# A change to a kernel

A Trainium2 kernel in Tile for eight cores. Each change is traced through the code before it is run; then its result is given, and at the end why.

## The reference

~~~python
import numpy as np
import jax
import jax.numpy as jnp
def _softmax(x, axis=-1):
    return jax.nn.softmax(x, axis=axis)
def _gelu(x):
    return jax.nn.gelu(x, approximate=True)
def _silu(x):
    return jax.nn.silu(x)
def _sigmoid(x):
    return jax.nn.sigmoid(x)
def _layernorm(x, axis=-1, eps=1e-05):
    m = jnp.mean(x, axis=axis, keepdims=True)
    v = jnp.var(x, axis=axis, keepdims=True)
    return (x - m) / jnp.sqrt(v + eps)
def _scatter_add(tgt, idx, src, axis=0):
    return tgt.at[idx].add(src)
def _segment_sum(src, seg, n):
    return jax.ops.segment_sum(src, seg, n)
kernel_name = 'mk_seq_postln_d1_jaxref_r8_4d3ddc'
def setup_float32(seed: int=0):
    np.random.seed(seed)
    _w = jnp.asarray
    def _L0_attn_setup():
        import jax, jax.numpy as jnp
        import numpy as np
        B, S, D_IN, D_OUT, H = (2, 256, 128, 128, 16)
        HD = D_OUT // H
        key = jax.random.key(0)
        ks = jax.random.split(key, 6)
        x = jax.random.normal(ks[0], (B, S, D_IN), jnp.float32)
        Wq = jax.random.normal(ks[1], (D_IN, D_OUT), jnp.float32) * 0.02
        Wk = jax.random.normal(ks[2], (D_IN, D_OUT), jnp.float32) * 0.02
        Wv = jax.random.normal(ks[3], (D_IN, D_OUT), jnp.float32) * 0.02
        Wo = jax.random.normal(ks[4], (D_OUT, D_OUT), jnp.float32) * 0.02
        bo = jax.random.normal(ks[5], (D_OUT,), jnp.float32) * 0.02
        return {'x': x, 'Wq': Wq, 'Wk': Wk, 'Wv': Wv, 'Wo': Wo, 'bo': bo}
    _L0_attn_in = _L0_attn_setup()
    def _L0_ffn_setup():
        import jax, jax.numpy as jnp
        import numpy as np
        B, N, D, E, MULT = (4, 256, 128, 8, 4)
        F = D * MULT
        def _top2_gate(xn, Wg):
            logits = jnp.einsum('bnd,ed->bne', xn, Wg)
            probs = jax.nn.softmax(logits, axis=-1)
            top1 = jnp.argmax(probs, axis=-1)
            t1v = jnp.take_along_axis(probs, top1[..., None], axis=-1)[..., 0]
            masked = jnp.where(jax.nn.one_hot(top1, probs.shape[-1], dtype=bool), -jnp.inf, probs)
            top2 = jnp.argmax(masked, axis=-1)
            t2v = jnp.take_along_axis(masked, top2[..., None], axis=-1)[..., 0]
            denom = t1v + t2v + 1e-09
            combine = jnp.stack([t1v / denom, t2v / denom], axis=-1)
            idx = jnp.stack([top1, top2], axis=-1)
            return (combine, idx)
        key = jax.random.key(0)
        ks = jax.random.split(key, 8)
        s_in = 1.0 / np.sqrt(D)
        s_hid = 1.0 / np.sqrt(F)
        return {'x': jax.random.normal(ks[0], (B, N, D), dtype=jnp.float32), 'gamma': jnp.ones((D,), dtype=jnp.float32), 'beta': jnp.zeros((D,), dtype=jnp.float32), 'Wg': jax.random.normal(ks[1], (E, D), dtype=jnp.float32) * s_in, 'W1': jax.random.normal(ks[2], (E, D, F), dtype=jnp.float32) * s_in, 'b1': jax.random.normal(ks[3], (E, F), dtype=jnp.float32) * 0.01, 'W2': jax.random.normal(ks[4], (E, F, D), dtype=jnp.float32) * s_hid, 'b2': jax.random.normal(ks[5], (E, D), dtype=jnp.float32) * 0.01}
    _L0_ffn_in = _L0_ffn_setup()
    _d = {'L0_attn_x': _L0_attn_in['x'], 'L0_attn_Wq': _L0_attn_in['Wq'], 'L0_attn_Wk': _L0_attn_in['Wk'], 'L0_attn_Wv': _L0_attn_in['Wv'], 'L0_attn_Wo': _L0_attn_in['Wo'], 'L0_attn_bo': _L0_attn_in['bo'], 'L0_ffn_gamma': _L0_ffn_in['gamma'], 'L0_ffn_beta': _L0_ffn_in['beta'], 'L0_ffn_Wg': _L0_ffn_in['Wg'], 'L0_ffn_W1': _L0_ffn_in['W1'], 'L0_ffn_b1': _L0_ffn_in['b1'], 'L0_ffn_W2': _L0_ffn_in['W2'], 'L0_ffn_b2': _L0_ffn_in['b2']}
    _x0 = _d['L0_attn_x']
    _d['L0_attn_x'] = jax.random.normal(jax.random.fold_in(jax.random.key(0), 1), (16, 512, 128), dtype=_x0.dtype)
    del _x0
    return _d
def reference_float32(L0_attn_x, L0_attn_Wq, L0_attn_Wk, L0_attn_Wv, L0_attn_Wo, L0_attn_bo, L0_ffn_gamma, L0_ffn_beta, L0_ffn_Wg, L0_ffn_W1, L0_ffn_b1, L0_ffn_W2, L0_ffn_b2):
    def _L0_attn_ref(x, Wq, Wk, Wv, Wo, bo):
        import jax, jax.numpy as jnp
        import numpy as np
        B, S, D_IN, D_OUT, H = (2, 256, 128, 128, 16)
        HD = D_OUT // H
        b, s, _ = x.shape
        def to_heads(t):
            return t.reshape(b, s, H, HD).transpose(0, 2, 1, 3)
        Q = to_heads(x @ Wq)
        K = to_heads(x @ Wk)
        V = to_heads(x @ Wv)
        scale = 1.0 / jnp.sqrt(jnp.asarray(HD, x.dtype))
        scores = jnp.einsum('bhqd,bhkd->bhqk', Q, K) * scale
        causal_mask = jnp.triu(jnp.ones((s, s), dtype=bool), k=1)
        scores = jnp.where(causal_mask, jnp.asarray(-1000000.0, scores.dtype), scores)
        weights = jax.nn.softmax(scores, axis=-1)
        attn = jnp.einsum('bhqk,bhkd->bhqd', weights, V)
        attn = attn.reshape(b, s, D_OUT)
        return attn @ Wo + bo
    def _L0_ffn_ref(x, gamma, beta, Wg, W1, b1, W2, b2):
        import jax, jax.numpy as jnp
        import numpy as np
        B, N, D, E, MULT = (4, 256, 128, 8, 4)
        F = D * MULT
        def _top2_gate(xn, Wg):
            logits = jnp.einsum('bnd,ed->bne', xn, Wg)
            probs = jax.nn.softmax(logits, axis=-1)
            top1 = jnp.argmax(probs, axis=-1)
            t1v = jnp.take_along_axis(probs, top1[..., None], axis=-1)[..., 0]
            masked = jnp.where(jax.nn.one_hot(top1, probs.shape[-1], dtype=bool), -jnp.inf, probs)
            top2 = jnp.argmax(masked, axis=-1)
            t2v = jnp.take_along_axis(masked, top2[..., None], axis=-1)[..., 0]
            denom = t1v + t2v + 1e-09
            combine = jnp.stack([t1v / denom, t2v / denom], axis=-1)
            idx = jnp.stack([top1, top2], axis=-1)
            return (combine, idx)
        residual = x
        mu = jnp.mean(x, axis=-1, keepdims=True)
        var = jnp.mean(jnp.square(x - mu), axis=-1, keepdims=True)
        xn = (x - mu) / jnp.sqrt(var + 1e-05) * gamma + beta
        combine, idx = _top2_gate(xn, Wg)
        n_expert = Wg.shape[0]
        onehot = jax.nn.one_hot(idx, n_expert, dtype=x.dtype)
        gates = jnp.einsum('bns,bnse->ebn', combine, onehot)
        def body(acc, params):
            w1, b1e, w2, b2e, g = params
            h = jax.nn.gelu(jnp.einsum('bnd,df->bnf', xn, w1) + b1e, approximate=True)
            y = jnp.einsum('bnf,fd->bnd', h, w2) + b2e
            return (acc + g[..., None] * y, None)
        out, _ = jax.lax.scan(body, jnp.zeros_like(x), (W1, b1, W2, b2, gates))
        return residual + out
    x = L0_attn_x
    x = _layernorm(x + _L0_attn_ref(x, L0_attn_Wq, L0_attn_Wk, L0_attn_Wv, L0_attn_Wo, L0_attn_bo), axis=-1)
    x = _layernorm(x + _L0_ffn_ref(x, L0_ffn_gamma, L0_ffn_beta, L0_ffn_Wg, L0_ffn_W1, L0_ffn_b1, L0_ffn_W2, L0_ffn_b2), axis=-1)
    return x
_drawn_inputs = setup_float32
def setup_float32(seed=0):
    import zlib
    import numpy as np
    out = dict(_drawn_inputs(seed))
    spreads = {'L0_ffn_gamma': (1.0, 0.2), 'L0_ffn_beta': (0.0, 0.1)}
    factors = {'L0_attn_Wq': 8.0,
     'L0_attn_Wk': 8.0,
     'L0_attn_Wv': 4.989,
     'L0_attn_Wo': 4.59,
     'L0_ffn_b1': 22.705,
     'L0_ffn_b2': 8.0}
    for name, (base, spread) in spreads.items():
        noise = np.random.default_rng([zlib.crc32(name.encode()), seed]).standard_normal(out[name].shape)
        drawn = base * np.exp(spread * noise) if base else spread * noise
        out[name] = jnp.asarray(drawn.astype(out[name].dtype))
    for name, factor in factors.items():
        out[name] = (out[name] * factor).astype(out[name].dtype)
    return out
def setup_inputs():
    return {k: jnp.asarray(v).astype(jnp.bfloat16) for k, v in setup_float32(0).items()}
def reference(**inputs):
    out = reference_float32(**{k: v.astype(jnp.float32) for k, v in inputs.items()})
    return jax.tree.map(lambda v: v.astype(jnp.bfloat16), out)
~~~

## The kernel

This version passes the check below. Lines that stand in the diff are not repeated here, as marked.

~~~python
import ml_dtypes
import numpy as np
import concourse.bass as bass
import concourse.tile as tile
from concourse import mybir
from concourse.libnrt import (
    PhysicalAddress,
    get_dma_mask_from_physical,
    logical_to_physical_core_id,
)
BF = mybir.dt.bfloat16
F32 = mybir.dt.float32
ALU = mybir.AluOpType
ACT = mybir.ActivationFunctionType
AX = mybir.AxisListType
ET = mybir.EngineType
_N_CORES = 8
EPS = 1e-5
NB, S, D = 2, 512, 128
H, HD = 16, 8
E, F = 8, 512
def input_shard_spec():
    return {"L0_attn_x": (("core_a", "core_b", "hbm"), None, None)}
def _const_tables():
    p = np.arange(128)
# ... lines 26 to 291 stand in the diff
~~~

## The check

Each version is built for the chip and then run in the instruction-level simulator with its race detector on. The run must end, and the outputs must be finite and agree with the reference within bounds. A version can fail by a data race, a semaphore race, a deadlock, NaN or inf, wrong values, a read of memory that it has not written, or a refusal by the build. The simulator fills memory that was never written with NaN and refuses most reads of bytes that still belong to an earlier tile. Tile gives a tile its slot at its first write; tiles of one tag take their slots in the order in which the code first writes them, while other ready work may be reordered; a deadlock over slots is found when the kernel is built. The race detector takes semaphore waits and drains, with what follows from them, as order. Queue order serves between TensorE's matmuls and transposes, except in the row-tile case below; on another engine it does not order a compute instruction's write after an earlier compute instruction's read, whatever the distance. It also counts as data races, when nothing orders them, two engines on one PSUM bank and 32-partition quadrant, reads included; two matmuls from different row tiles of one tiling mode into one bank and quadrant; and two Pool instructions in which different Q7 cores both read or both write the same 16 partitions, the cores being counted from each operand's start partition. A wait on an engine's compute instruction covers its earlier compute instructions. Most reads of SBUF or PSUM bytes last written under another tensor's name are refused, padding included.

## Change 1, to the kernel above

~~~diff
--- before.py
+++ after.py
@@ -26,266 +26,360 @@
     ident = np.eye(128, dtype=np.float32)
     maskv = (p[:, None] // 32 == np.arange(32)[None, :] // 8).astype(np.float32)
     tri = (np.arange(32)[None, :] >= p[:, None] % 32).astype(np.float32)
-    maskk = ((p[:, None] % 32) // 8 == np.arange(4)[None, :]).astype(np.float32)
-    bf = np.concatenate([ident, maskv, tri], axis=1).astype(ml_dtypes.bfloat16)
-    return bf, maskk.astype(np.float32)
+    maskk = np.repeat(((p[:, None] % 32) // 8 == np.arange(4)[None, :]), 32, axis=1).astype(np.float32)
+    return np.concatenate([ident, maskk, maskv, tri], axis=1).astype(ml_dtypes.bfloat16)
+UNITS = [[0]] + [[i, 16 - i] for i in range(1, 8)] + [[8]]
+STEPS = [(kbs, pr) for kbs in UNITS for pr in range(2)]
+SCALE = float(1.0 / np.sqrt(8.0))
 def kernel(tc: tile.TileContext, ins: dict, outs: list) -> None:
     nc = tc.nc
-    x = ins["L0_attn_x"]
-    out = outs[0]
-    cbf_np, maskk_np = _const_tables()
-    cbf_d = nc.inline_tensor(cbf_np, name="cbf")
-    maskk_d = nc.inline_tensor(maskk_np, name="maskk_c")
+    cbf_d = nc.inline_tensor(_const_tables(), name="cbf")
     from contextlib import ExitStack
     with ExitStack() as ctx:
-        const = ctx.enter_context(tc.sbuf_pool(name="const", bufs=1))
-        work = ctx.enter_context(tc.sbuf_pool(name="work", bufs=2))
-        ptp = ctx.enter_context(tc.sbuf_pool(name="ptp", bufs=4))
-        hp = ctx.enter_context(tc.sbuf_pool(name="hp", bufs=4))
-        ps_sc = ctx.enter_context(tc.psum_pool(name="ps_sc", bufs=2))
-        ps_nd = ctx.enter_context(tc.psum_pool(name="ps_nd", bufs=1))
-        ps_m = ctx.enter_context(tc.psum_pool(name="ps_m", bufs=2))
-        x_sb = [const.tile([128, 4, D], BF, name=f"x_sb{b}") for b in range(NB)]
-        cbf = const.tile([128, 192], BF, name="cbf_sb")
-        maskk = const.tile([128, 4], F32, name="maskk")
-        wq = const.tile([128, 128], BF, name="wq")
-        wk = const.tile([128, 128], BF, name="wk")
-        wv = const.tile([128, 128], BF, name="wv")
-        for b in range(NB):
-            nc.sync.dma_start(out=x_sb[b][:], in_=x[b].rearrange("(t p) d -> p t d", p=128))
-        nc.scalar.dma_start(out=cbf[:], in_=cbf_d[:])
-        nc.scalar.dma_start(out=maskk[:], in_=maskk_d[:])
-        nc.sync.dma_start(out=wk[:], in_=ins["L0_attn_Wk"][:])
-        nc.scalar.dma_start(out=wq[:], in_=ins["L0_attn_Wq"][:])
-        nc.sync.dma_start(out=wv[:], in_=ins["L0_attn_Wv"][:])
-        ident = cbf[:, 0:128]
-        maskv = cbf[:, 128:160]
-        tri = cbf[:, 160:192]
-        wo_big = const.tile([128, 16, 4, 128], BF, name="wo_big")
-        nc.gpsimd.memset(wo_big[:], 0.0)
-        wo_r = ins["L0_attn_Wo"].rearrange("(q d) n -> d q n", d=8)
-        for h in range(16):
-            g = h // 4
-            eng = nc.sync if h % 2 == 0 else nc.gpsimd
-            eng.dma_start(out=wo_big[8 * h:8 * h + 8, :, g, :], in_=wo_r)
-        bo_bc = const.tile([128, D], BF, name="bo_bc")
-        nc.gpsimd.dma_start(out=bo_bc[:], in_=ins["L0_attn_bo"][:].partition_broadcast(128))
-        gam = const.tile([128, 1], BF, name="gam")
-        bet = const.tile([128, 1], BF, name="bet")
-        nc.gpsimd.dma_start(out=gam[:], in_=ins["L0_ffn_gamma"][:].rearrange("(d o) -> d o", o=1))
-        nc.gpsimd.dma_start(out=bet[:], in_=ins["L0_ffn_beta"][:].rearrange("(d o) -> d o", o=1))
-        wg = const.tile([8, 128], BF, name="wg")
-        nc.gpsimd.dma_start(out=wg[:], in_=ins["L0_ffn_Wg"][:])
-        b1sb = const.tile([32, 128], BF, name="b1sb")
-        nc.gpsimd.dma_start(out=b1sb[:], in_=ins["L0_ffn_b1"].rearrange("e (c p) -> (e c) p", p=128))
-        b2sb = const.tile([8, 128], BF, name="b2sb")
-        nc.gpsimd.dma_start(out=b2sb[:], in_=ins["L0_ffn_b2"][:])
-        w1 = const.tile([128, E, F], BF, name="w1")
-        w2 = const.tile([128, E, 4, D], BF, name="w2")
-        for e in range(0, E, 2):
-            nc.sync.dma_start(out=w1[:, e:e + 2, :], in_=ins["L0_ffn_W1"][e:e + 2].rearrange("e d f -> d e f"))
-            nc.sync.dma_start(out=w2[:, e:e + 2], in_=ins["L0_ffn_W2"][e:e + 2].rearrange("e (c p) d -> p e c d", p=128))
-        ones = const.tile([128, 32], BF, name="ones")
-        nc.vector.tensor_copy(out=ones[:], in_=maskv)
-        xb = [const.tile([128, 4, D], F32, name=f"xb{b}") for b in range(NB)]
-        for b in range(NB):
-            nc.gpsimd.tensor_tensor(out=xb[b][:], in0=x_sb[b][:], in1=bo_bc[:].unsqueeze(1).to_broadcast([128, 4, D]), op=ALU.add)
-        nhalf = const.tile([128, 8], F32, name="nhalf")
-        nc.gpsimd.memset(nhalf[:], -0.5)
-        wgt = const.tile([128, 8], BF, name="wgt")
+        _body(tc, nc, ctx, ins, outs[0], cbf_d)
+def _body(tc, nc, ctx, ins, out, cbf_d):
+    x = ins["L0_attn_x"]
+    V, P, A, T = nc.vector, nc.gpsimd, nc.scalar, nc.tensor
+    const = ctx.enter_context(tc.sbuf_pool(name="const", bufs=1))
+    work = ctx.enter_context(tc.sbuf_pool(name="work", bufs=2))
+    ptp = ctx.enter_context(tc.sbuf_pool(name="ptp", bufs=6))
+    hp = ctx.enter_context(tc.sbuf_pool(name="hp", bufs=3))
+    drp = ctx.enter_context(tc.tile_pool(name="drp", bufs=2, space=bass.MemoryType.DRAM))
+    ps_sc = ctx.enter_context(tc.psum_pool(name="ps_sc", bufs=2))
+    ps_nd = ctx.enter_context(tc.psum_pool(name="ps_nd", bufs=1))
+    ps_m = ctx.enter_context(tc.psum_pool(name="ps_m", bufs=2))
+    ctx.enter_context(tc.manual_schedule())
+    x_sb = [const.tile([128, 4, D], BF, name=f"x_sb{b}") for b in range(NB)]
+    cbf = const.tile([128, 320], BF, name="cbf_sb")
+    wq = const.tile([128, 128], BF, name="wq")
+    wk = const.tile([128, 128], BF, name="wk")
+    wv = const.tile([128, 128], BF, name="wv")
+    wo = const.tile([128, 128], BF, name="wo")
+    nc.sync.dma_start(out=x_sb[0][:], in_=x[0].rearrange("(p t) d -> p t d", t=4))
+    A.dma_start(out=cbf[:], in_=cbf_d[:])
+    nc.sync.dma_start(out=wk[:], in_=ins["L0_attn_Wk"][:])
+    A.dma_start(out=wq[:], in_=ins["L0_attn_Wq"][:])
+    nc.sync.dma_start(out=wv[:], in_=ins["L0_attn_Wv"][:])
+    nc.sync.dma_start(out=x_sb[1][:], in_=x[1].rearrange("(p t) d -> p t d", t=4))
+    nc.sync.dma_start(out=wo[:], in_=ins["L0_attn_Wo"][:])
+    ident = cbf[:, 0:128]
+    maskk = cbf[:, 128:256].rearrange("p (j c) -> p j c", j=4)
+    maskv = cbf[:, 256:288]
+    tri = cbf[:, 288:320]
+    warm = const.tile([128, 1], F32, name="warm")
+    V.memset(warm[:], 0.0)
+    A.activation(warm[:], warm[:], ACT.Exp)
+    ones = const.tile([128, 32], BF, name="ones")
+    V.memset(ones[:], 1.0)
+    nhalf = const.tile([128, 8], F32, name="nhalf")
+    P.memset(nhalf[:], -0.5)
+    econst = const.tile([128, 32], F32, name="econst")
+    P.memset(econst[:], float(np.e))
+    bo_bc = const.tile([128, D], BF, name="bo_bc")
+    P.dma_start(out=bo_bc[:], in_=ins["L0_attn_bo"][:].partition_broadcast(128))
+    gam = const.tile([128, 1], BF, name="gam")
+    bet = const.tile([128, 1], BF, name="bet")
+    P.dma_start(out=gam[:], in_=ins["L0_ffn_gamma"][:].rearrange("(d o) -> d o", o=1))
+    P.dma_start(out=bet[:], in_=ins["L0_ffn_beta"][:].rearrange("(d o) -> d o", o=1))
+    wg = const.tile([8, 128], BF, name="wg")
+    P.dma_start(out=wg[:], in_=ins["L0_ffn_Wg"][:])
+    b1sb = const.tile([32, 128], BF, name="b1sb")
+    P.dma_start(out=b1sb[:], in_=ins["L0_ffn_b1"].rearrange("e (c p) -> (e c) p", p=128))
+    b2sb = const.tile([8, 128], BF, name="b2sb")
+    P.dma_start(out=b2sb[:], in_=ins["L0_ffn_b2"][:])
+    w1 = const.tile([128, E, F], BF, name="w1")
+    w2 = const.tile([128, E, 4, D], BF, name="w2")
+    for e in range(0, E, 2):
+        nc.sync.dma_start(out=w1[:, e:e + 2, :], in_=ins["L0_ffn_W1"][e:e + 2].rearrange("e d f -> d e f"))
+        nc.sync.dma_start(out=w2[:, e:e + 2], in_=ins["L0_ffn_W2"][e:e + 2].rearrange("e (c p) d -> p e c d", p=128))
+    xb = [const.tile([128, 4, D], F32, name=f"xb{b}") for b in range(NB)]
+    qt = [const.tile([128, S], BF, name=f"qt{b}") for b in range(NB)]
+    xt = [const.tile([128, S], BF, name=f"xt{b}") for b in range(NB)]
+    kbd = [const.tile([128, 16, 4, 32], BF, name=f"kbd{b}") for b in range(NB)]
+    vbd = [const.tile([128, 16, 4, 32], BF, name=f"vbd{b}") for b in range(NB)]
+    wgt = const.tile([128, 8], BF, name="wgt")
+    b1t = const.tile([128, 32], F32, name="b1t")
+    gt = [const.tile([128, 4, 8], F32, name=f"gt{b}") for b in range(NB)]
+    x2 = [const.tile([128, 4, D], F32, name=f"x2{b}") for b in range(NB)]
+    xnt = [const.tile([128, S], BF, name=f"xnt{b}") for b in range(NB)]
+    acc = [const.tile([128, 4, D], F32, name=f"acc{b}") for b in range(NB)]
+    attnT = [const.tile([128, 16, 32], BF, name=f"attnT{b}") for b in range(NB)]
+    mine = [const.tile([128, 4, D], BF, name=f"mine{b}") for b in range(NB)]
+    recv = [const.tile([128, _N_CORES, 4, D], BF, name=f"recv{b}") for b in range(NB)]
+    def prep_small():
         t = ps_m.tile([128, 512], BF, name="misc")
-        nc.tensor.transpose(t[:, 0:8], wg[:], ident[0:8, 0:8])
-        nc.tensor.transpose(t[:, 8:40], b1sb[:], ident[0:32, 0:32])
-        nc.vector.tensor_copy(out=wgt[:], in_=t[:, 0:8])
-        b1t = const.tile([128, 32], F32, name="b1t")
-        nc.vector.tensor_copy(out=b1t[:], in_=t[:, 8:40])
-        qt, kbd, vbd = [], [], []
-        for b in range(NB):
-            xt = work.tile([128, S], BF, name="xt")
-            t = ps_m.tile([128, 512], BF, name="misc")
-            for i in range(4):
-                nc.tensor.transpose(t[:, i * 128:(i + 1) * 128], x_sb[b][:, i, :], ident)
-            nc.vector.tensor_copy(out=xt[:], in_=t[:])
-            q = const.tile([128, S], BF, name=f"qt{b}")
-            t = ps_m.tile([128, 512], F32, name="misc")
-            nc.tensor.matmul(t[:], wq[:], xt[:], start=True, stop=True)
-            nc.vector.tensor_copy(out=q[:], in_=t[:])
-            kt = work.tile([128, S], BF, name="kt")
-            t = ps_m.tile([128, 512], F32, name="misc")
-            nc.tensor.matmul(t[:], wk[:], xt[:], start=True, stop=True)
-            nc.vector.tensor_copy(out=kt[:], in_=t[:])
-            kb_t = const.tile([128, 16, 4, 32], BF, name=f"kbd{b}")
+        T.transpose(t[:, 0:8], wg[:], ident[0:8, 0:8])
+        T.transpose(t[:, 8:40], b1sb[:], ident[0:32, 0:32])
+        V.tensor_copy(out=wgt[:], in_=t[:, 0:8])
+        V.tensor_copy(out=b1t[:], in_=t[:, 8:40])
+    def prep_xt(b):
+        t = ps_m.tile([128, 4, 128], BF, name="misc")
+        for i in range(4):
+            T.transpose(t[:, i], x_sb[b][:, i, :], ident)
+        V.tensor_copy(out=xt[b][:].rearrange("d (p t) -> d t p", t=4), in_=t[:])
+    ktp = {}
+    def prep_k(b):
+        ktp[b] = ps_m.tile([128, 16, 32], F32, name="misc")
+        T.matmul(ktp[b][:].rearrange("p k c -> p (k c)"), wk[:], xt[b][:], start=True, stop=True)
+    def prep_kbd(b, k4):
+        V.tensor_tensor(out=kbd[b][:, k4 * 4:k4 * 4 + 4], in0=ktp[b][:, k4 * 4:k4 * 4 + 4].unsqueeze(2).to_broadcast([128, 4, 4, 32]),
+                        in1=maskk.unsqueeze(1).to_broadcast([128, 4, 4, 32]), op=ALU.mult)
+    def prep_q(b, eng):
+        t = ps_m.tile([128, 512], F32, name="misc")
+        T.matmul(t[:], wq[:], xt[b][:], start=True, stop=True)
+        if eng is A:
+            A.copy(out=qt[b][:], in_=t[:])
+        else:
+            eng.tensor_copy(out=qt[b][:], in_=t[:])
+    def prep_v(b, k4):
+        t = ps_m.tile([128, 512], F32, name="misc")
+        for i in range(4):
+            kb = k4 * 4 + i
             for j in range(4):
-                nc.vector.tensor_scalar(kb_t[:, :, j, :], kt[:].rearrange("p (k c) -> p k c", c=32), maskk[:, j:j + 1], None, op0=ALU.mult)
-            v = const.tile([128, 16, 4, 32], BF, name=f"vbd{b}")
-            xt4 = work.tile([128, 16, 4, 32], BF, name="xt4")
-            for j in range(4):
-                nc.vector.tensor_copy(out=xt4[:, :, j, :], in_=xt[:].rearrange("p (k c) -> p k c", c=32))
-            for k4 in range(4):
-                t = ps_m.tile([128, 512], F32, name="misc")
-                for i in range(4):
-                    kb = k4 * 4 + i
-                    lhs = xt4[:, kb].rearrange("p j c -> p (j c)")
-                    nc.tensor.matmul(t[:, i * 128:(i + 1) * 128], lhs, wv[:], start=True, stop=True)
-                nc.vector.tensor_tensor(
-                    out=v[:, k4 * 4:k4 * 4 + 4].rearrange("p k g c -> p (k g) c"),
-                    in0=t[:].rearrange("p (a c) -> p a c", c=32),
-                    in1=maskv.unsqueeze(1).to_broadcast([128, 16, 32]), op=ALU.mult)
-            qt.append(q)
-            kbd.append(kb_t)
-            vbd.append(v)
-        units = [[0]] + [[i, 16 - i] for i in range(1, 8)] + [[8]]
-        scale = float(1.0 / np.sqrt(8.0))
-        last_exp = None
-        abds = []
-        for b in range(NB):
-            num = ps_nd.tile([128, S], F32, name="num")
-            den = ps_nd.tile([128, S], F32, name="den")
-            for u, kbs in enumerate(units):
-                w_tot = sum(512 - 32 * kb for kb in kbs)
-                for pr in range(2):
-                    sc = ps_sc.tile([128, 2, 512], F32, name="sc")
-                    pt = ptp.tile([128, 2, 512], BF, name="pt")
-                    c0 = 0
-                    for kb in kbs:
-                        w = 512 - 32 * kb
-                        for gi in range(2):
-                            g = pr * 2 + gi
-                            nc.tensor.matmul(sc[:, gi, c0:c0 + w],
-                                             kbd[b][32 * g:32 * g + 32, kb].rearrange("p j c -> p (j c)"),
-                                             qt[b][32 * g:32 * g + 32, 32 * kb:512],
-                                             start=True, stop=True)
-                        c0 += w
-                    last_exp = nc.scalar.activation(pt[:, :, 0:w_tot], sc[:, :, 0:w_tot], ACT.Exp, scale=scale)
-                    c0 = 0
-                    for kb in kbs:
-                        w = 512 - 32 * kb
-                        nc.vector.tensor_tensor(out=pt[:, :, c0:c0 + 32], in0=pt[:, :, c0:c0 + 32],
-                                                in1=tri.unsqueeze(1).to_broadcast([128, 2, 32]), op=ALU.mult)
-                        for gi in range(2):
-                            g = pr * 2 + gi
-                            first = kb == 0
-                            last = kb == 8
-                            nc.tensor.matmul(num[32 * g:32 * g + 32, 32 * kb:512], vbd[b][:, kb, g, :],
-                                             pt[:, gi, c0:c0 + w], start=first, stop=last, skip_group_check=True)
-                            nc.tensor.matmul(den[32 * g:32 * g + 32, 32 * kb:512], ones[:],
-                                             pt[:, gi, c0:c0 + w], start=first, stop=last, skip_group_check=True)
-                        c0 += w
-            rec = work.tile([128, S], F32, name="rec")
-            nc.vector.reciprocal(rec[:], den[:])
-            at = work.tile([128, S], BF, name="at")
-            nc.vector.tensor_tensor(out=at[:].rearrange("p (i q) -> p q i", i=16), in0=num[:].rearrange("p (q i) -> p q i", i=16),
-                                    in1=rec[:].rearrange("p (q i) -> p q i", i=16), op=ALU.mult)
-            abd = const.tile([128, 16, 4, 32], BF, name=f"abd{b}")
-            for j in range(4):
-                nc.vector.tensor_scalar(abd[:, :, j], at[:].rearrange("p (i q) -> p i q", i=16), maskk[:, j:j + 1], None, op0=ALU.mult)
-            abds.append(abd)
-        recv = const.tile([128, _N_CORES, NB, 4, D], BF, name="recv")
-        mine = const.tile([128, NB, 4, D], BF, name="mine")
-        for b in range(NB):
-            pj = ps_m.tile([128, 4, D], F32, name="misc")
-            for qi in range(16):
-                lhs = abds[b][:, qi].rearrange("p j q -> p (j q)")
-                nc.tensor.matmul(pj[:].rearrange("p t d -> p (t d)"), lhs,
-                                 wo_big[:, qi].rearrange("p g n -> p (g n)"), start=qi == 0, stop=qi == 15)
-            z = work.tile([128, 4, D], F32, name="z")
-            nc.vector.tensor_tensor(out=z[:], in0=pj[:], in1=xb[b][:], op=ALU.add)
-            st = work.tile([128, 4, 6], F32, name="st")
-            mv = work.tile([128, 4, 2], F32, name="mv")
-            for i in range(4):
-                nc.vector.bn_stats(st[:, i], z[:, i])
-                nc.vector.bn_aggr(mv[:, i], st[:, i])
-            vv = work.tile([128, 2, 4], F32, name="vv")
-            nc.vector.tensor_scalar(vv[:, 0], mv[:, :, 1], EPS, None, op0=ALU.add)
-            nc.vector.tensor_scalar(vv[:, 1], mv[:, :, 1], 1.0 + EPS, EPS * EPS, op0=ALU.mult, op1=ALU.add)
-            rr = work.tile([128, 2, 4], F32, name="rr")
-            nc.gpsimd.tensor_tensor(out=rr[:], in0=vv[:], in1=nhalf[:].rearrange("p (a c) -> p a c", a=2), op=ALU.pow)
-            r1x2 = work.tile([128, 4], F32, name="r1x2")
-            nc.vector.tensor_scalar(r1x2[:], rr[:, 0], 2.0, None, op0=ALU.mult)
-            xh = work.tile([128, 4, D], BF, name="xh")
-            x2 = work.tile([128, 4, D], F32, name="x2")
-            for i in range(4):
-                nc.vector.tensor_scalar(xh[:, i], z[:, i], mv[:, i, 0:1], rr[:, 1, i:i + 1], op0=ALU.subtract, op1=ALU.mult)
-                nc.vector.tensor_scalar(x2[:, i], z[:, i], mv[:, i, 0:1], r1x2[:, i:i + 1], op0=ALU.subtract, op1=ALU.mult)
-            t = ps_m.tile([128, 512], BF, name="misc")
-            for i in range(4):
-                nc.tensor.transpose(t[:, i * 128:(i + 1) * 128], xh[:, i, :], ident)
-            xnt = work.tile([128, S], BF, name="xnt")
-            nc.vector.tensor_scalar(xnt[:], t[:], gam[:], bet[:], op0=ALU.mult, op1=ALU.add)
-            lg = ps_m.tile([128, 4, 8], F32, name="misc")
-            for i in range(4):
-                nc.tensor.matmul(lg[:, i], xnt[:, i * 128:(i + 1) * 128], wgt[:], start=True, stop=True)
-            lgs = work.tile([128, 4, 8], F32, name="lgs")
-            nc.vector.tensor_copy(out=lgs[:], in_=lg[:])
-            m8 = work.tile([128, 4, 8], F32, name="m8")
-            for i in range(4):
-                nc.vector.max(m8[:, i], lgs[:, i])
-            ex = work.tile([128, 4, 8], F32, name="ex")
-            nc.vector.tensor_tensor(out=ex[:], in0=lgs[:], in1=m8[:, :, 0:1].to_broadcast([128, 4, 8]), op=ALU.subtract)
-            nc.scalar.activation(ex[:], ex[:], ACT.Exp)
-            zs = work.tile([128, 4], F32, name="zs")
-            nc.vector.tensor_reduce(zs[:], ex[:], axis=AX.X, op=ALU.add)
-            msk = work.tile([128, 4, 8], F32, name="msk")
-            nc.vector.tensor_tensor(out=msk[:], in0=lgs[:], in1=m8[:, :, 1:2].to_broadcast([128, 4, 8]), op=ALU.is_ge)
-            nc.vector.tensor_tensor(out=ex[:], in0=ex[:], in1=msk[:], op=ALU.mult)
-            ts = work.tile([128, 4], F32, name="ts")
-            nc.vector.tensor_reduce(ts[:], ex[:], axis=AX.X, op=ALU.add)
-            nc.vector.scalar_tensor_tensor(ts[:], zs[:], 1e-9, ts[:], op0=ALU.mult, op1=ALU.add)
-            nc.vector.reciprocal(ts[:], ts[:])
-            gt = work.tile([128, 4, 8], F32, name="gt")
-            nc.vector.tensor_tensor(out=gt[:], in0=ex[:], in1=ts[:].unsqueeze(2).to_broadcast([128, 4, 8]), op=ALU.mult)
-            gtb = work.tile([128, 4, 8], BF, name="gtb")
-            nc.vector.tensor_copy(out=gtb[:], in_=gt[:])
-            t = ps_m.tile([128, 512], BF, name="misc")
-            for i in range(4):
-                nc.tensor.transpose(t[0:8, i * 128:(i + 1) * 128], gtb[:, i, :], ident)
-            gtt = work.tile([8, S], BF, name="gtt")
-            nc.vector.tensor_copy(out=gtt[:], in_=t[0:8, :])
-            t = ps_m.tile([128, 4, D], F32, name="misc")
-            for i in range(4):
-                nc.tensor.matmul(t[:, i], gtt[:, i * 128:(i + 1) * 128], b2sb[:], start=True, stop=True)
-            acc = work.tile([128, 4, D], F32, name="acc")
-            nc.vector.tensor_tensor(out=acc[:], in0=t[:], in1=x2[:], op=ALU.add)
-            for e in range(E):
-                ht = hp.tile([128, 4, S], BF, name="ht")
-                for c in range(4):
-                    hps = ps_sc.tile([128, 2, 512], F32, name="sc")
-                    nc.tensor.matmul(hps[:, 0], w1[:, e, c * 128:(c + 1) * 128], xnt[:], start=True, stop=True)
-                    nc.scalar.activation(ht[:, c], hps[:, 0], ACT.Gelu_apprx_tanh, bias=b1t[:, e * 4 + c:e * 4 + c + 1])
-                y = ps_m.tile([128, 4, D], F32, name="misc")
-                for i in range(4):
-                    for c in range(4):
-                        nc.tensor.matmul(y[:, i], ht[:, c, i * 128:(i + 1) * 128], w2[:, e, c], start=c == 0, stop=c == 3)
-                for i in range(4):
-                    nc.vector.scalar_tensor_tensor(acc[:, i], y[:, i], gt[:, i, e:e + 1], acc[:, i], op0=ALU.mult, op1=ALU.add)
-            for i in range(4):
-                nc.vector.bn_stats(st[:, i], acc[:, i])
-                nc.vector.bn_aggr(mv[:, i], st[:, i])
-            v3 = work.tile([128, 4], F32, name="v3")
-            nc.vector.tensor_scalar(v3[:], mv[:, :, 1], EPS, None, op0=ALU.add)
-            r3 = work.tile([128, 4], F32, name="r3")
-            nc.gpsimd.tensor_tensor(out=r3[:], in0=v3[:], in1=nhalf[:, 0:4], op=ALU.pow)
-            for i in range(4):
-                nc.vector.tensor_scalar(mine[:, b, i], acc[:, i], mv[:, i, 0:1], r3[:, i:i + 1], op0=ALU.subtract, op1=ALU.mult)
-        with tc.collective(replica_groups=[list(range(8))], shared_outs=[recv[:]], sems=1) as cc:
-            recv_sem = cc.sems[0]
-            for arm in tc.SwitchCoreId(engines=[ET.Pool, ET.SP], n=128):
-                rank = arm.logical % 8
-                root = logical_to_physical_core_id(arm.logical - rank, arm.node_id_4)
-                ra = PhysicalAddress.from_phys(root, node_id=arm.node_id_4)
-                if rank != 0:
-                    mask = get_dma_mask_from_physical(arm.pa.phys, root)
-                    cc.remote_dma(recv[:, rank], mine[:], remote_sem=recv_sem, pid=ra.pnc,
-                                  routing_id=ra.rid, dma_engine_mask=mask)
-                else:
-                    cc.wait_entry_barrier(synchronizes=[recv[:]])
-                    total = 0
-                    for r in range(1, 8):
-                        src = logical_to_physical_core_id(arm.logical + r, arm.node_id_4)
-                        total += bin(get_dma_mask_from_physical(src, root)).count("1")
-                    cc.wait_inc(recv_sem, total, acquire=[recv[:]])
-                    o = out.rearrange("(r b) (t p) d -> r b p t d", b=NB, p=128)
-                    for r in range(8):
-                        for b in range(NB):
-                            src = mine[:, b] if r == 0 else recv[:, r, b]
-                            nc.sync.dma_start(out=o[r, b], in_=src)
+                T.matmul(t[32 * j:32 * j + 32, i * 128:(i + 1) * 128], xt[b][:, kb * 32:kb * 32 + 32], wv[:],
+                         start=True, stop=True, skip_group_check=True)
+        V.tensor_tensor(out=vbd[b][:, k4 * 4:k4 * 4 + 4].rearrange("p k g c -> p (k g) c"),
+                        in0=t[:].rearrange("p (a c) -> p a c", c=32),
+                        in1=maskv.unsqueeze(1).to_broadcast([128, 16, 32]), op=ALU.mult)
+    sct, ptt, ndt = {}, {}, {}
+    def wid(kbs):
+        return sum(512 - 32 * kb for kb in kbs)
+    def att_s(b, n):
+        kbs, pr = STEPS[n]
+        sc = ps_sc.tile([128, 2, 512], F32, name="sc")
+        c0 = 0
+        for kb in kbs:
+            w = 512 - 32 * kb
+            for gi in range(2):
+                g = pr * 2 + gi
+                T.matmul(sc[:, gi, c0:c0 + w], kbd[b][32 * g:32 * g + 32, kb].rearrange("p j c -> p (j c)"),
+                         qt[b][32 * g:32 * g + 32, 32 * kb:512], start=True, stop=True)
+            c0 += w
+        pt = ptp.tile([128, 2, 512], BF, name="pt")
+        A.activation(pt[:, :, 0:c0], sc[:, :, 0:c0], ACT.Exp, scale=SCALE)
+        c0 = 0
+        for kb in kbs:
+            V.tensor_tensor(out=pt[:, :, c0:c0 + 32], in0=pt[:, :, c0:c0 + 32],
+                            in1=tri.unsqueeze(1).to_broadcast([128, 2, 32]), op=ALU.mult)
+            c0 += 512 - 32 * kb
+        ptt[b, n] = pt
+    def att_pv(b, n):
+        kbs, pr = STEPS[n]
+        pt = ptt.pop((b, n))
+        if n == 0:
+            for i in range(2):
+                ndt[i] = ps_nd.tile([128, S], F32, name=f"nd{i}")
+        nd = ndt[pr]
+        c0 = 0
+        for kb in kbs:
+            w = 512 - 32 * kb
+            first, last = kb == 0, kb == 8
+            for dn in range(2):
+                for gi in range(2):
+                    o = ((dn ^ pr) * 64) + 32 * gi
+                    lhs = ones[:] if dn else vbd[b][:, kb, pr * 2 + gi, :]
+                    T.matmul(nd[o:o + 32, 32 * kb:512], lhs, pt[:, gi, c0:c0 + w],
+                             start=first, stop=last, skip_group_check=True)
+            c0 += w
+    rect, att_t, scr = {}, {}, {}
+    def att_norm(b, pr):
+        if pr == 0:
+            rect[b] = work.tile([128, S], F32, name="rec")
+            att_t[b] = work.tile([128, 16, 32], BF, name="at")
+            scr[b] = drp.tile([128, S], BF, name="scr")
+        nd = ndt[pr]
+        lo, ot = pr * 64, 64 - pr * 64
+        V.reciprocal(rect[b][lo:lo + 64], nd[ot:ot + 64, :])
+        V.tensor_tensor(out=att_t[b][lo:lo + 64].rearrange("p i q -> p q i"), in0=nd[lo:lo + 64].rearrange("p (q i) -> p q i", i=16),
+                        in1=rect[b][lo:lo + 64].rearrange("p (q i) -> p q i", i=16), op=ALU.mult)
+        nc.sync.dma_start(out=scr[b][lo:lo + 64, :], in_=att_t[b][lo:lo + 64].rearrange("p i q -> p (i q)"))
+    def att_shuffle(b):
+        src = scr[b][:].rearrange("(h d) (q c) -> d q h c", d=8, c=32)
+        for i in range(8):
+            nc.sync.dma_start(out=attnT[b][i::8], in_=src[i])
+    mvt = {}
+    def ffn_pre1(b):
+        pj = ps_m.tile([128, 4, D], F32, name="misc")
+        av = attnT[b][:].rearrange("p h c -> p (h c)")
+        for t in range(4):
+            T.matmul(pj[:, t], av[:, t::4], wo[:], start=True, stop=True)
+        z = work.tile([128, 4, D], F32, name="z")
+        V.tensor_tensor(out=z[:], in0=pj[:], in1=xb[b][:], op=ALU.add)
+        st = work.tile([128, 4, 6], F32, name="st")
+        mv = work.tile([128, 4, 2], F32, name="mv")
+        for i in range(4):
+            V.bn_stats(st[:, i], z[:, i])
+        for i in range(4):
+            V.bn_aggr(mv[:, i], st[:, i])
+        vv = work.tile([128, 2, 4], F32, name="vv")
+        V.tensor_scalar(vv[:, 0], mv[:, :, 1], EPS, None, op0=ALU.add)
+        V.tensor_scalar(vv[:, 1], mv[:, :, 1], 1.0 + EPS, EPS * EPS, op0=ALU.mult, op1=ALU.add)
+        rr = work.tile([128, 2, 4], F32, name="rr")
+        P.tensor_tensor(out=rr[:], in0=vv[:], in1=nhalf[:].rearrange("p (a c) -> p a c", a=2), op=ALU.pow)
+        mvt[b] = (z, mv, rr)
+    def ffn_pre2(b):
+        z, mv, rr = mvt[b]
+        xh = work.tile([128, 4, D], BF, name="xh")
+        r1x2 = work.tile([128, 4], F32, name="r1x2")
+        for i in range(4):
+            V.tensor_scalar(xh[:, i], z[:, i], mv[:, i, 0:1], rr[:, 1, i:i + 1], op0=ALU.subtract, op1=ALU.mult)
+        P.tensor_scalar(r1x2[:], rr[:, 0], 2.0, None, op0=ALU.mult)
+        for i in range(4):
+            P.tensor_scalar(x2[b][:, i], z[:, i], mv[:, i, 0:1], r1x2[:, i:i + 1], op0=ALU.subtract, op1=ALU.mult)
+        t = ps_m.tile([128, 512], BF, name="misc")
+        for i in range(4):
+            T.transpose(t[:, i * 128:(i + 1) * 128], xh[:, i, :], ident)
+        V.tensor_scalar(xnt[b][:], t[:], gam[:], bet[:], op0=ALU.mult, op1=ALU.add)
+        lg = ps_m.tile([128, 4, 8], F32, name="misc")
+        for i in range(4):
+            T.matmul(lg[:, i], xnt[b][:, i * 128:(i + 1) * 128], wgt[:], start=True, stop=True)
+        lgs = work.tile([128, 4, 8], F32, name="lgs")
+        V.tensor_copy(out=lgs[:], in_=lg[:])
+        m8 = work.tile([128, 4, 8], F32, name="m8")
+        for i in range(4):
+            V.max(m8[:, i], lgs[:, i])
+        ex = work.tile([128, 4, 8], F32, name="ex")
+        V.tensor_tensor(out=ex[:], in0=lgs[:], in1=m8[:, :, 0:1].to_broadcast([128, 4, 8]), op=ALU.subtract)
+        P.tensor_tensor(out=ex[:], in0=econst[:].rearrange("p (a c) -> p a c", a=4), in1=ex[:], op=ALU.pow)
+        msk = work.tile([128, 4, 8], F32, name="msk")
+        V.tensor_tensor(out=msk[:], in0=lgs[:], in1=m8[:, :, 1:2].to_broadcast([128, 4, 8]), op=ALU.is_ge)
+        mvt[b] = (ex, msk)
+    def ffn_pre3(b):
+        ex, msk = mvt[b]
+        zs = work.tile([128, 4], F32, name="zs")
+        V.tensor_reduce(zs[:], ex[:], axis=AX.X, op=ALU.add)
+        V.tensor_tensor(out=ex[:], in0=ex[:], in1=msk[:], op=ALU.mult)
+        ts = work.tile([128, 4], F32, name="ts")
+        V.tensor_reduce(ts[:], ex[:], axis=AX.X, op=ALU.add)
+        V.scalar_tensor_tensor(ts[:], zs[:], 1e-9, ts[:], op0=ALU.mult, op1=ALU.add)
+        V.reciprocal(ts[:], ts[:])
+        V.tensor_tensor(out=gt[b][:], in0=ex[:], in1=ts[:].unsqueeze(2).to_broadcast([128, 4, 8]), op=ALU.mult)
+        gtb = work.tile([128, 4, 8], BF, name="gtb")
+        V.tensor_copy(out=gtb[:], in_=gt[b][:])
+        t = ps_m.tile([128, 512], BF, name="misc")
+        for i in range(4):
+            T.transpose(t[0:8, i * 128:(i + 1) * 128], gtb[:, i, :], ident)
+        gtt = work.tile([8, S], BF, name="gtt")
+        V.tensor_copy(out=gtt[:], in_=t[0:8, :])
+        t = ps_m.tile([128, 4, D], F32, name="misc")
+        for i in range(4):
+            T.matmul(t[:, i], gtt[:, i * 128:(i + 1) * 128], b2sb[:], start=True, stop=True)
+        V.tensor_tensor(out=acc[b][:], in0=t[:], in1=x2[b][:], op=ALU.add)
+    htt = {}
+    def moe_up(b, e):
+        ht = hp.tile([128, 4, S], BF, name="ht")
+        for c2 in range(2):
+            hps = ps_sc.tile([128, 2, 512], F32, name="sc")
+            for k in range(2):
+                c = c2 * 2 + k
+                T.matmul(hps[:, k], w1[:, e, c * 128:(c + 1) * 128], xnt[b][:], start=True, stop=True)
+                A.activation(ht[:, c], hps[:, k], ACT.Gelu_apprx_tanh, bias=b1t[:, e * 4 + c:e * 4 + c + 1])
+        htt[b, e] = ht
+    def moe_down(b, e):
+        ht = htt.pop((b, e))
+        y = ps_nd.tile([128, 4, D], F32, name=f"nd{e % 2}")
+        for i in range(4):
+            for c in range(4):
+                T.matmul(y[:, i], ht[:, c, i * 128:(i + 1) * 128], w2[:, e, c], start=c == 0, stop=c == 3)
+        for i in range(4):
+            V.scalar_tensor_tensor(acc[b][:, i], y[:, i], gt[b][:, i, e:e + 1], acc[b][:, i], op0=ALU.mult, op1=ALU.add)
+    def final_ln(b):
+        st = work.tile([128, 4, 6], F32, name="st")
+        mv = work.tile([128, 4, 2], F32, name="mv")
+        for i in range(4):
+            V.bn_stats(st[:, i], acc[b][:, i])
+        for i in range(4):
+            V.bn_aggr(mv[:, i], st[:, i])
+        v3 = work.tile([128, 4], F32, name="v3")
+        V.tensor_scalar(v3[:], mv[:, :, 1], EPS, None, op0=ALU.add)
+        r3 = work.tile([128, 4], F32, name="r3")
+        P.tensor_tensor(out=r3[:], in0=v3[:], in1=nhalf[:, 0:4], op=ALU.pow)
+        for i in range(4):
+            V.tensor_scalar(mine[b][:, i], acc[b][:, i], mv[:, i, 0:1], r3[:, i:i + 1], op0=ALU.subtract, op1=ALU.mult)
+    def send(cc, b):
+        recv_sem = cc.sems[b]
+        for arm in tc.SwitchCoreId(engines=[ET.Pool, ET.SP], n=128):
+            rank = arm.logical % 8
+            root = logical_to_physical_core_id(arm.logical - rank, arm.node_id_4)
+            ra = PhysicalAddress.from_phys(root, node_id=arm.node_id_4)
+            if rank != 0:
+                mask = get_dma_mask_from_physical(arm.pa.phys, root)
+                cc.remote_dma(recv[b][:, rank], mine[b][:], remote_sem=recv_sem, pid=ra.pnc,
+                              routing_id=ra.rid, dma_engine_mask=mask)
+            else:
+                if b == 0:
+                    cc.wait_entry_barrier(synchronizes=[recv[0][:], recv[1][:]])
+                o = out.rearrange("(r b) (p t) d -> b p r (t d)", b=NB, t=4)[b]
+                nc.sync.dma_start(out=o[:, 0], in_=mine[b][:].rearrange("p t d -> p (t d)"))
+                total = 0
+                for r in range(1, 8):
+                    src = logical_to_physical_core_id(arm.logical + r, arm.node_id_4)
+                    total += bin(get_dma_mask_from_physical(src, root)).count("1")
+                cc.wait_inc(recv_sem, total, acquire=[recv[b][:]])
+                nc.sync.dma_start(out=o[:, 1:8], in_=recv[b][:, 1:8].rearrange("p r t d -> p r (t d)"))
+    prep_xt(0)
+    prep_k(0)
+    prep_kbd(0, 0)
+    prep_q(0, A)
+    fill = {}
+    def add(b, n, f):
+        fill.setdefault((b, n), []).append(f)
+    order = [0, 3, 1, 2]
+    for i, k4 in enumerate(order):
+        if i > 0:
+            add(0, i - 1, lambda k4=k4: prep_kbd(0, k4))
+        add(0, i, lambda k4=k4: prep_v(0, k4))
+    add(0, 5, prep_small)
+    add(0, 6, lambda: prep_xt(1))
+    add(0, 7, lambda: prep_k(1))
+    for i, k4 in enumerate(order):
+        add(0, 8 + i, lambda k4=k4: prep_kbd(1, k4))
+    add(0, 12, lambda: prep_q(1, V))
+    for i, k4 in enumerate(order):
+        add(0, 13 + i, lambda k4=k4: prep_v(1, k4))
+    add(1, 1, lambda: att_norm(0, 0))
+    add(1, 1, lambda: att_norm(0, 1))
+    add(1, 1, lambda: att_shuffle(0))
+    add(1, 10, lambda: ffn_pre1(0))
+    add(1, 12, lambda: ffn_pre2(0))
+    add(1, 15, lambda: ffn_pre3(0))
+    for b in range(NB):
+        P.tensor_tensor(out=xb[b][:], in0=x_sb[b][:], in1=bo_bc[:].unsqueeze(1).to_broadcast([128, 4, D]), op=ALU.add)
+    seq = [(b, n) for b in range(NB) for n in range(18)]
+    pv = []
+    for idx, (b, n) in enumerate(seq):
+        att_s(b, n)
+        pv.append((b, n))
+        for f in fill.get((b, n), []):
+            f()
+        lag = 2 if not (b == 1 and n < 5) else 4
+        while len(pv) > lag:
+            att_pv(*pv.pop(0))
+    while pv:
+        att_pv(*pv.pop(0))
+    moe_up(0, 0)
+    att_norm(1, 0)
+    att_norm(1, 1)
+    att_shuffle(1)
+    mseq = [(b, e) for b in range(NB) for e in range(E)]
+    def moe(i):
+        b, e = mseq[i]
+        if i + 1 < len(mseq):
+            moe_up(*mseq[i + 1])
+        moe_down(b, e)
+        if (b, e) == (0, 4):
+            ffn_pre1(1)
+        if (b, e) == (0, 5):
+            ffn_pre2(1)
+        if (b, e) == (0, 6):
+            ffn_pre3(1)
+        if (b, e) == (1, 1):
+            final_ln(0)
+    for i in range(14):
+        moe(i)
+    with tc.collective(replica_groups=[list(range(8))], shared_outs=[recv[0][:], recv[1][:]], sems=2) as cc:
+        send(cc, 0)
+        moe(14)
+        moe(15)
+        final_ln(1)
+        send(cc, 1)
~~~

### Trace

1. Hunks in the diff's order.
   - `maskk` widens to 128 bf16 columns inside `cbf`, now [128, 320].
   - The pools change: `ptp` 6, `hp` 3, a DRAM pool `drp`, and `manual_schedule`.
   - x is loaded as `(p t)`.
   - `prep_xt`, `prep_k`, `prep_kbd`, `prep_q` and `prep_v` share the tag `misc`. `ktp` stays alive across calls.
   - `att_s` and `att_pv` split the attention. `nd0`/`nd1` replace `num`/`den`.
   - `att_norm` and `att_shuffle` go through DRAM `scr` to `attnT`, and `wo` replaces `wo_big`.
   - `ffn_pre1..3`, `moe_up`, `moe_down` and `final_ln` are split. Softmax in the gate uses Pool `pow`.
   - `send` runs twice, on two semaphores.
   - The driver has `fill`, `seq`, the list `pv` and `lag`.

2. Constants. The columns are ident 0:128, maskk 128:256, maskv 256:288 and tri 288:320, and the concatenation is in that order. `maskk` repeated 32 times and viewed as j=4, c=32 gives (p%32)//8==j for every c. Each slice matches its table.

3. x order. `x_sb[p,t]` is row 4p+t. The transposes give t[d,i,p], and the copy writes `xt` at 4p+t, so `xt` is in natural order. `xb`, `pj[:, t]` from `av[:, t::4]`, and `out` with `(p t)` all use the same row map.

4. PSUM. `sc` takes 2 banks × 2, `nd0` and `nd1` take 2, `misc` takes 2: eight banks, which fit exactly. In `att_s` row tile g=2pr writes bank `sc[:,0]` and g=2pr+1 writes `sc[:,1]`. Do different row tiles meet in one bank? Step n+2 has the same pr as n, and 18 steps per batch keep the parity, so a slot keeps its row tiles. A reused slot also waits for the Exp that read it.

5. `prep_v` writes four column tiles, `t[32*j:32*j+32, ...]`, each with `start=True`. The Trainium skill's PSUM page says that the start flag clears bits, not data, over the bank and the quadrants written. Nothing accumulates later, so earlier columns stay. The mask then leaves V for head 4g+j on partitions 32j.

6. Slots of `misc`. `ktp[0]` lives from `prep_k(0)` through the kbd call at fill (0,2), while `prep_q(0)` and three `prep_v` tiles are made. Does that deadlock with two slots? Allocation takes from a free pool. xt's slot is freed and serves q, then v in turn, each consumed by its own copy before the next tile. For batch 1 no other `misc` tile falls between `prep_k(1)` and its last kbd. No cycle shows.

7. `att_pv` layout. pr=0: num at partitions 0 and 32, den at 64 and 96. pr=1: the reverse. kb=0 is first, covering columns 0:512 with `start`, and kb=8 is last, at steps 16 and 17. Widths: [0] gives 512, [1,15] gives 480+32=512, [8] gives 256, which fit `pt`.

8. Availability for batch 0. `att_s(0,2)` needs kb 1 and 15: `prep_kbd(0,3)` ran at (0,0). `att_pv(0,2)`, popped at (0,4), needs vbd group 3, made at (0,1). kb 4 and 12 come at step 8, with groups 1 made by then. All are written first.

9. The driver, run by hand. Each trip does `att_s`, `pv.append`, the fills, then `while len(pv) > lag`.
   - (0,0), (0,1): length 1, 2, no pop. (0,2): length 3 > 2, pops (0,0).
   - (0,9), a middle trip: pops (0,7).
   - (0,17): length 3, pops (0,15). Left: (0,16), (0,17).
   - (1,0): `lag` is 4 because `b == 1 and n < 5`. Length 3, no pop.
   - (1,1): length 4. The fills run now: `att_norm(0, 0)`, `att_norm(0, 1)`, `att_shuffle(0)`. Then 4 > 4 is false, so no pop.
   - (1,2): length 5, pops (0,16). (1,3): pops (0,17). (1,4): pops (1,0), which makes the new `nd` tiles.

10. Question: does anything make `att_norm(0, pr)` see steps 16 and 17? Those steps are `STEPS` with kbs [8]. Their matmuls are traced two trips after `V.reciprocal(rect[b][lo:lo + 64], nd[ot:ot + 64, :])`. Dependencies follow traced order, so the late matmuls become writes after the read and wait for it. Nothing re-reads `nd` afterwards: `rect`, `att_t` and `scr` are already taken, and (1,0) takes new tiles. `ndt` still holds batch 0's tiles at (1,1), so no KeyError or unwritten read arises. The `nd` columns were all written by kb=0, so the values are finite and den is positive.

11. Consequence. For batch 0 of every core, queries 256 to 511 lose keys 256 to 287 in both numerator and denominator. For queries 256 to 287 these include the query's own key. Size: q and k have deviation about 0.16·√128≈1.8, so scores have about 1.8²·√8/√8≈3.3. The softmax is peaked, and in roughly 6 to 12 per cent of (query, head) pairs the dominant key can fall in the lost block. V has deviation near 1.1 and Wo near 0.09 over 128 terms, so the projected change is a visible part of an attention term of order one half, and it can also flip expert choices. A quarter of the rows are affected by this.

12. Could it be refused earlier? The matmuls have `skip_group_check=True`, and the PSUM page says that a synchronised read of a partial sum is allowed. Batch 1's flush, `while pv: att_pv(...)`, precedes `att_norm(1, 0)`, so batch 1 is complete.

13. Shuffle. `at` holds [p, i, q] with query 16q+i. `attnT[d+8q, h, c]` takes head h, dim d, query 16c+q, which matches the reference's raw reshape: row 32h+s//16, column 8(s%16)+d. The DMA destination steps partitions in dim 0 only. `scr`'s two writes precede the reads, and Tile tracks the tile.

14. Operands. `V.tensor_tensor` in `att_norm` and the others take at most one PSUM input each. Pool touches only SBUF. `attnT` and `recv` are small beside 208 KiB. `ptp`'s 6 slots cover the 5 outstanding `pt`. `moe_down` reuses `nd0`/`nd1` after `att_norm(1, *)`.

15. `send`. One entry barrier at b=0 covers both `recv` tiles. Each batch waits on its own `cc.sems[b]` for its own total before reading `recv[b]`. No increments mix.

16. Weighing. The fault found is certain on every schedule: batch 0 is normalised before its last key block is accumulated. It orders cleanly and stays finite, so the forecast is that the run ends and the comparison fails. The remaining doubt is the width of the bounds.

Verdict before the run: it gives wrong values (chance of passing: 6 in 100).

### Result

The version gave wrong values.

~~~text
AssertionError: relative error 4.189601e-01 > 2e-2
assert 0.4189601188036172 < 0.02
~~~

## Why change 1 failed

Another version passed the same check. Against the failing version (the hunks that bear on the fault; 3 others are left out):

~~~diff
--- before.py
+++ after.py
@@ -318,28 +319,28 @@
                 cc.wait_inc(recv_sem, total, acquire=[recv[b][:]])
                 nc.sync.dma_start(out=o[:, 1:8], in_=recv[b][:, 1:8].rearrange("p r t d -> p r (t d)"))
     prep_xt(0)
-    prep_k(0)
-    prep_kbd(0, 0)
-    prep_q(0, A)
+    prep_k(0, A)
+    prep_q(0, V)
+    prep_kbd(0, 0, V)
     fill = {}
     def add(b, n, f):
         fill.setdefault((b, n), []).append(f)
     order = [0, 3, 1, 2]
     for i, k4 in enumerate(order):
         if i > 0:
-            add(0, i - 1, lambda k4=k4: prep_kbd(0, k4))
+            add(0, i - 1, lambda k4=k4: prep_kbd(0, k4, P))
         add(0, i, lambda k4=k4: prep_v(0, k4))
     add(0, 5, prep_small)
     add(0, 6, lambda: prep_xt(1))
-    add(0, 7, lambda: prep_k(1))
+    add(0, 7, lambda: prep_k(1, V))
     for i, k4 in enumerate(order):
-        add(0, 8 + i, lambda k4=k4: prep_kbd(1, k4))
+        add(0, 8 + i, lambda k4=k4: prep_kbd(1, k4, P))
     add(0, 12, lambda: prep_q(1, V))
     for i, k4 in enumerate(order):
         add(0, 13 + i, lambda k4=k4: prep_v(1, k4))
-    add(1, 1, lambda: att_norm(0, 0))
-    add(1, 1, lambda: att_norm(0, 1))
-    add(1, 1, lambda: att_shuffle(0))
+    add(1, 0, lambda: att_norm(0, 0))
+    add(1, 0, lambda: att_norm(0, 1))
+    add(1, 0, lambda: att_shuffle(0))
     add(1, 10, lambda: ffn_pre1(0))
     add(1, 12, lambda: ffn_pre2(0))
     add(1, 15, lambda: ffn_pre3(0))
@@ -350,11 +351,10 @@
     for idx, (b, n) in enumerate(seq):
         att_s(b, n)
         pv.append((b, n))
+        while pv and (pv[0][0] < b or len(pv) > (4 if b == 1 and n < 5 else 2)):
+            att_pv(*pv.pop(0))
         for f in fill.get((b, n), []):
             f()
-        lag = 2 if not (b == 1 and n < 5) else 4
-        while len(pv) > lag:
-            att_pv(*pv.pop(0))
     while pv:
         att_pv(*pv.pop(0))
     moe_up(0, 0)
~~~

One fault is where batch 0 is normalised. `add(1, 1, lambda: att_norm(0, 0))` and its two companions run as fills at (1,1), before `while len(pv) > lag: att_pv(*pv.pop(0))`, and `lag` is 4 for `b == 1 and n < 5`. At (1,1) `pv` holds (0,16), (0,17), (1,0), (1,1): four entries, so no pop has happened since (0,17). Those two pending steps are kb=8, the last key block. `V.reciprocal(rect[b][lo:lo + 64], nd[ot:ot + 64, :])` and the product therefore read `nd` without keys 256 to 287, for queries 256 to 511. The late matmuls are traced after the read, become writes that wait for it, and their sums are never read. Everything is ordered and finite, so only the comparison, 4.189601e-01 against 2e-2, fails.

The rule comes from the code: Tile takes dependencies in traced order, so a consumer traced early reads a partial sum.

In the driver hunk the new `while pv and (pv[0][0] < b or ...)` drains every batch-0 step at (1,0), and stands before the fill loop; the norm, moved to (1,0), follows it. This cures that fault. The engine edits printed there do not bear on it; three hunks are not printed. A chip would execute the same instruction order and lose the same keys (not run).

The trace in hindsight. The forecast was right, for a real cause. Step 9 decided it by running `pv` to four entries at (1,1), and step 10 showed why nothing restores the order; step 11 named the lost keys. Recounted: 18 steps per batch, (0,15) popped at (0,17), (0,16) at (1,2), (0,17) at (1,3); all agree. One count in step 10 is off: it puts the matmuls of both late steps two trips after the reciprocal at (1,1), but by step 9's own list (0,16) is traced one trip later, at (1,2), and only (0,17) two trips later, at (1,3). Both still come after the read, so the conclusion stands. Step 11's score size and share of pairs are estimates, not counts; the result settles only that the error far exceeds the bound, which closes step 16's doubt about its width. The message names neither rows nor a batch, so the link to queries 256 to 511 rests on the code. Step 6's argument on slots of `misc` is borne out, since the build gave a program that ran to the comparison.

To carry over. When accumulation steps are delayed through a pending list, run the list by hand at the batch boundary and check that the last accumulating step is issued before the code that reads the sum; Tile orders what was traced, not what was meant.
